# A change to a kernel

A Trainium2 kernel in raw Bass. Each change is traced through the code before it is run; then its result is given, and at the end why.

## The inputs

The reference program's inputs, by name, type and shape:

~~~text
x: float32 [32, 64, 256]
ctx_1024: float32 [32, 64, 128]
pos_1xS: int32 [1, 64]
mask_BxS_ik0: int32 [32, 64]
L0_xattn_ln_in_w: float32 [256]
L0_xattn_ln_post_attn_w: float32 [256]
L0_xattn_ln_post_cross_w: float32 [256]
L0_xattn_v_qkv: float32 [256, 768]
L0_xattn_l_qkv: float32 [256, 768]
L0_xattn_v_dense: float32 [256, 256]
L0_xattn_l_dense: float32 [256, 256]
L0_xattn_cq_w: float32 [256, 128]
L0_xattn_ckv_w: float32 [128, 256]
L0_xattn_cdense_w: float32 [128, 256]
L0_xattn_v_gate: float32 [256, 688]
L0_xattn_v_up: float32 [256, 688]
L0_xattn_v_down: float32 [688, 256]
L0_xattn_l_gate: float32 [256, 688]
L0_xattn_l_up: float32 [256, 688]
L0_xattn_l_down: float32 [688, 256]
L1_xattn_W_mem: float32 [256, 128]
L1_xattn_W_gate: float32 [256, 512]
L1_xattn_b_gate: float32 [256]
L1_xattn_norm_w: float32 [256]
~~~

## The kernel

This version passes the check below. Parts that the changes do not touch are left out, as marked.

~~~python
from contextlib import ExitStack
import numpy as np
import concourse.bass as bass
from concourse import mybir
F32 = mybir.dt.float32
F32R = mybir.dt.float32r
BF16 = mybir.dt.bfloat16
I32 = mybir.dt.int32
ALU = mybir.AluOpType
ACT = mybir.ActivationFunctionType
AX = mybir.AxisListType
P = 128
BATCH, SEQ, H = 32, 64, 256
NH, HD = 16, 16
CC, CHD = 128, 8
INTER = 688
N_TOK = BATCH * SEQ
TILES = 2
GT = TILES * P
GROUPS = N_TOK // GT
HC = H // P
NJ = 6
JW = -(-INTER // NJ)
JWS = [min(JW, INTER - j * JW) for j in range(NJ)]
PAIRS = NH // 2
EPS = 1e-6
NEG = -1.0e30
C_ID, C_ST, C_H16, C_H8, C_CAUS, C_BLK, C_ROPE, C_IOTA, C_END = np.cumsum(
    [0, P, SEQ, 4, 8, SEQ, P, 2 * HD, 1]).tolist()
# ... lines 30 to 45 left out
def xattn_kernel(nc, d, out):
    ctx = ExitStack()
    with ctx:
        def sb(name, shape, dt=F32):
            return ctx.enter_context(nc.sbuf_tensor(name, shape, dt))
        def sem(name):
# ... lines 52 to 58 stand in the diff
        w_cdense = sb("w_cdense", [P, H])
# ... lines 60 to 62 left out
        w_norm = sb("w_norm", [P, H])
        ln = sb("ln", [P, 3, HC])
        cst = sb("cst", [P, C_END])
        ident = cst[:, C_ID:C_ID + P]
# ... lines 67 to 74 stand in the diff
        route_t = sb("route_t", [P, 2, TILES * GROUPS])
        pow_eps = sb("pow_eps", [P, 2])
        x_sb = sb("x_sb", [P, TILES, H])
        xT = sb("xT", [P, HC, GT])
        xs = [[sb(f"xs_{e}{s}", [P, HC, GT], F32R) for s in ("hi", "lo")] for e in "vl"]
# ... lines 80 to 82 left out
        rstd = sb("rstd", [P, 4, TILES])
# ... lines 84 to 105 stand in the diff
        mp = [sb(f"mp{t}", [P, 2 * H]) for t in range(TILES)]
        mw = [sb(f"mw{t}", [P, P]) for t in range(TILES)]
# ... lines 108 to 115 stand in the diff
        Z = [ctx.enter_context(nc.psum_tensor(f"z_ps{t}", [P, 512], F32)) for t in range(TILES)]
        B = [ctx.enter_context(nc.psum_tensor(f"b_ps{t}", [P, 512], F32)) for t in range(TILES)]
# ... lines 118 to 129 stand in the diff
        def tl(n, t):
# ... lines 131 to 173 stand in the diff
            def load_xT(n):
# ... lines 175 to 185 left out
            def load_ctx_b(n):
                if not first(n):
                    sp.wait_ge(S["mem_ps"], tl(n, 1) - 2)
                sp.dma_start(ctxT_b[:, :], d["ctxT"][:, bass.ds(n * GT, GT)]).then_inc(S["ld_cb"], 16)
# ... lines 190 to 203 stand in the diff
            load_xT(1)
# ... lines 205 to 219 left out
        def _(act):
            for c in range(HC):
                act.dma_start(w_cq[:, c, :], d["L0_xattn_cq_w"][c * P:(c + 1) * P, :]).then_inc(S["ld_wa"], 16)
                for e, k in enumerate("vl"):
                    act.dma_start(w_dense[:, c, e, :], d[f"L0_xattn_{k}_dense"][c * P:(c + 1) * P, :]).then_inc(S["ld_wa"], 16)
            act.dma_start(w_ckv[:, :], d["L0_xattn_ckv_w"]).then_inc(S["ld_wa"], 16)
# ... lines 226 to 251 stand in the diff
                v = Y[t][:, 0:H].rearrange("p (a e k) -> p a e k", e=2, k=HD)
                for b in range(2):
                    rows = slice(b * SEQ, (b + 1) * SEQ)
                    for e in range(2):
                        act.activation(vb[t][e * SEQ:(e + 1) * SEQ, b, :, e, 0:HD], v[rows, :, e, :], ACT.Copy,
                                       scale=rstd[rows, 0, t:t + 1]).then_inc(S["vb_ready"], 1)
            def qkT(n, t):
                act.wait_ge(S["q_ps"], tl(n, t))
                act.activation(qT[t][:, :, :], Z[t][:, :].rearrange("p (g q) -> p g q", g=4), ACT.Copy).then_inc(S["qT_ready"], 1)
# ... lines 261 to 275 left out
            def cproj(n, t):
                act.wait_ge(S["ckv_ps"], tl(n, t))
                for b in range(2):
                    rows = slice(b * SEQ, (b + 1) * SEQ)
                    act.activation(qkz[t][rows, 2:4, b * SEQ:(b + 1) * SEQ],
                                   X[t][rows, 0:CC].rearrange("p (g c) -> p g c", g=2), ACT.Copy).then_inc(S["ck_ev"], 1)
                v = X[t][:, CC:2 * CC].rearrange("p (a e k) -> p a e k", e=2, k=CHD)
# ... lines 283 to 289 stand in the diff
            def cscore(n, t):
                act.wait_ge(S["csub"], tl(n, t))
                act.activation(E[t][:, :], E[t][:, :], ACT.Exp, scale=CHD ** -0.5).then_inc(S["cexp"], 1)
            def cprobT(n, t):
# ... lines 294 to 301 left out
            def miT(n, t):
                act.wait_ge(S["miT_ps"], n + 1)
                if not first(n):
                    act.wait_ge(S["gu_ps"], NJ * n)
                act.activation(ms[1][0][:, :, :], B[0][:, :].rearrange("p (c q) -> p c q", c=HC), ACT.Copy).then_inc(S["mh_ready"], 1)
# ... lines 307 to 314 stand in the diff
            def mem(n, t):
                act.wait_ge(S["mem_ps"], tl(n, t))
                act.activation(mp[t][:, :], B[t][:, :], ACT.Copy).then_inc(S["mem_ready"], 1)
            def mscore(n, t):
# ... lines 319 to 327 left out
            def gate(n, t):
                act.wait_ge(S["zb_ready"], tl(n, t))
                act.activation(z[t][:, :], z[t][:, :], ACT.Tanh, scale=0.5).then_inc(S["tz_ready"], 1)
                act.wait_ge(S["fused_ready"], tl(n, t))
# ... lines 332 to 338 stand in the diff
            dve.tensor_copy(ident_h[:, :], ident).then_inc(S["cst_ready"], 1)
# ... lines 340 to 346 stand in the diff
            dve.tensor_tensor(pos_f[:, 2, :], pos_f[:, 0, :], pos_f[:, 1, :], ALU.add).then_inc(S["pos_step"], 1)
            dve.wait_ge(S["pos_step"], 3)
            dve.tensor_scalar(pos_f[:, 0, :], pos_f[:, 2, :], 0.0, float(SEQ - 1), ALU.max, ALU.min).then_inc(S["pos_step"], 1)
# ... lines 350 to 355 left out
            dve.tensor_scalar(route_t[:, 1, :], Z[1][:, 0:TILES * GROUPS], -1.0, 1.0, ALU.mult, ALU.add).then_inc(S["route_t_ready"], 1)
            dve.wait_ge(S["ld_ln"], 16)
# ... lines 358 to 373 stand in the diff
                if not first(n):
# ... lines 375 to 379 left out
                def table(a, b):
                    return rope_r[:, t, a:b].unsqueeze(1).to_broadcast([P, 2 * NH, b - a])
# ... lines 382 to 395 stand in the diff
                dve.tensor_reduce(mx[:, t, :], s, AX.X, ALU.max).then_inc(max_ready, 1)
                dve.wait_ge(max_ready, tl(n, t))
                dve.tensor_tensor(E[t][:, :].rearrange("p (h k) -> p h k", k=SEQ), s,
                                  mx[:, t, :].unsqueeze(2).to_broadcast([P, NH, SEQ]), ALU.subtract).then_inc(sub_ready, 1)
            def score(n, t):
# ... lines 401 to 424 left out
            def cproj(n, t):
                dve.wait_ge(S["cq_ps"], tl(n, t))
                dve.wait_ge(S["r2"], tl(n, t))
                for b in range(2):
                    rows = slice(b * SEQ, (b + 1) * SEQ)
                    dve.tensor_scalar(qkz[t][rows, 0:2, b * SEQ:(b + 1) * SEQ],
                                      Y[t][rows, 0:CC].rearrange("p (g c) -> p g c", g=2),
# ... lines 432 to 438 stand in the diff
                dve.wait_ge(S["cpT_psy"], tl(n, t))
                dve.tensor_copy(pT[t][:, 4:8, :], Y[t].rearrange("p (a q) -> p a q", a=4)).then_inc(S["cpT_ready"], 1)
            def cpv(n, t):
                normed(t, n, CHD, S["cpv_ps"], S["crec"], S["catt_ready"])
            def cdense(n, t):
# ... lines 444 to 446 left out
                dve.tensor_tensor(h2[t][:, :], X[t][:, 0:H], h1[t][:, :], ALU.add).then_inc(S["h2_ready"], 1)
            def miT(n, t):
# ... lines 449 to 463 stand in the diff
                if not first(n):
                    dve.wait_ge(S["out_ready"], tl(n, t) - 2)
                routed_add(h3[t][:, :], B[t], h2[t][:, :], n, t, S["h3a"], S["h3_ready"])
            def mscore(n, t):
# ... lines 468 to 475 left out
            def gate(n, t):
# ... lines 477 to 482 stand in the diff
                                         op0=ALU.add, op1=ALU.mult).then_inc(S["gm_ready"], 1)
                dve.wait_ge(S["gm_ready"], tl(n, t))
# ... lines 485 to 504 stand in the diff
            pool.memset(pow_eps[:, 1:2], EPS).then_inc(S["small_ready"], 1)
            pool.memset(ones[:, :], 1.0).then_inc(S["small_ready"], 1)
# ... lines 507 to 549 stand in the diff
                for b in range(2):
                    rows = slice(b * SEQ, (b + 1) * SEQ)
                    pool.tensor_tensor(qkz[t][rows, :, b * SEQ:(b + 1) * SEQ],
# ... lines 553 to 558 stand in the diff
                inv_rms(2, t, n, S["ss2"], S["r3v"], S["r3"])
                pool.wait_ge(S["r3"], tl(n, t))
                if not first(n):
# ... lines 562 to 571 stand in the diff
                (sh, sl), (mh, ml) = stationary, moving
                pe.matmul(o, sh, mh, start=start, stop=False)
                pe.matmul(o, sh, ml, start=False, stop=False)
                return pe.matmul(o, sl, mh, start=False, stop=stop)
# ... lines 576 to 580 left out
            for i in range(TILES * GROUPS):
                last = pe.matmul(Z[1][:, i:i + 1], route[0:1, i * P:(i + 1) * P], ones[:, :], start=True, stop=True)
# ... lines 583 to 592 stand in the diff
# ... lines 593 to 597 left out
            def turn(n, t, groups, q_ps, k_ps):
                for g in range(groups):
# ... lines 600 to 606 stand in the diff
                pe.wait_ge(S["vb_ready"], 4 * tl(n, t))
                turn(n, t, 4, S["q_ps"], S["k_ps"])
            def score(n, t):
# ... lines 610 to 623 left out
# ... lines 624 to 640 stand in the diff
                    last = pe.transpose(Y[t][:, c * P:(c + 1) * P], att[t][:, c * P:(c + 1) * P], ident)
                last.then_inc(S["attT_ps"], 1)
            def dense(n, t):
# ... lines 644 to 663 left out
            def cqkT(n, t):
                pe.wait_ge(S["cq_ev"], 2 * tl(n, t))
                pe.wait_ge(S["ck_ev"], 2 * tl(n, t))
                turn(n, t, 2, S["cQ_ps"], S["cK_ps"])
# ... lines 668 to 674 left out
            def cprobT(n, t):
                pe.wait_ge(S["cexp"], tl(n, t))
                turn_probs(t, S["cpT_psx"], S["cpT_psy"])
# ... lines 678 to 684 stand in the diff
            def cdense(n, t):
                pe.wait_ge(S["cattT_ready"], tl(n, t))
                pe.matmul(X[t][:, 0:H], attT[t][:, 0, :], w_cdense[:, :], start=True, stop=True).then_inc(S["cdense_ps"], 1)
            def miT(n, t):
                if not first(n):
                    pe.wait_ge(S["out_ready"], 2 * n)
                for t in range(TILES):
                    pe.wait_ge(S["mi_ready"], tl(n, t))
                    for c in range(HC):
                        last = pe.transpose(B[0][:, c * GT + t * P:c * GT + (t + 1) * P], mi[t][:, c * P:(c + 1) * P], ident)
# ... lines 695 to 703 stand in the diff
                    for e in range(2):
                        for c in range(HC):
                            last = split_product(bank[0:w, g * GT:(g + 1) * GT],
                                                 [w_gu[s][:, g, e, c, j * JW:j * JW + w] for s in range(2)],
                                                 [ms[e][s][:, c, :] for s in range(2)],
                                                 start=(e == 0 and c == 0), stop=(e == 1 and c == HC - 1))
# ... lines 710 to 721 stand in the diff
                for c in range(HC):
                    last = pe.transpose(B[t][:, c * P:(c + 1) * P], h3[t][:, c * P:(c + 1) * P], ident)
# ... lines 724 to 729 stand in the diff
# ... lines 730 to 732 left out
            def mscore(n, t):
# ... lines 734 to 764 left out
        types=a["mask_BxS_ik0"].reshape(1, N_TOK), pos=a["pos_1xS"],
        W_memT=a["L1_xattn_W_mem"].T, W_gateT=a["L1_xattn_W_gate"].T, b_gate=a["L1_xattn_b_gate"], w_norm=a["L1_xattn_norm_w"],
        ln=np.stack(norms).reshape(3 * HC, P).T, consts=shape_constants(),
# ... lines 768 to 778 left out
~~~

## The check

Each version is built for the chip and then run in the instruction-level simulator with its race detector on. The run must end, and the outputs must be finite and agree with the reference within bounds. A version can fail by a data race, a semaphore race, a deadlock, NaN or inf, wrong values, a read of memory that it has not written, or a refusal by the build. The simulator fills memory that was never written with NaN and refuses most reads of bytes that still belong to an earlier tile. The race detector takes semaphore waits and drains, with what follows from them, as order. Queue order serves between TensorE's matmuls and transposes, except in the row-tile case below; on another engine it does not order a compute instruction's write after an earlier compute instruction's read, whatever the distance. It also counts as data races, when nothing orders them, two engines on one PSUM bank and 32-partition quadrant, reads included; two matmuls from different row tiles of one tiling mode into one bank and quadrant; and two Pool instructions in which different Q7 cores both read or both write the same 16 partitions, the cores being counted from each operand's start partition. A wait on an engine's compute instruction covers its earlier compute instructions. Most reads of SBUF or PSUM bytes last written under another tensor's name are refused, padding included.

## Change 1, to the kernel above

~~~diff
--- before.py
+++ after.py
@@ -52,7 +52,7 @@
             return ctx.enter_context(nc.semaphore(name))
         w_qkv = [sb(f"w_qkv_{s}", [P, 2, HC, 3 * H], F32R) for s in ("hi", "lo")]
         w_gu = [sb(f"w_gu_{s}", [P, 2, 2, HC, INTER], F32R) for s in ("hi", "lo")]
-        w_down = sb("w_down", [JW, NJ, 2, H])
+        w_down = [sb(f"w_down_{s}", [JW, NJ, 2, H], F32R) for s in ("hi", "lo")]
         w_dense = sb("w_dense", [P, HC, 2, H])
         w_cq = sb("w_cq", [P, HC, CC])
         w_ckv = sb("w_ckv", [P, 2 * CC])
@@ -67,8 +67,6 @@
         ident_h = sb("ident_h", [P, P], BF16)
         causal_h = sb("causal_h", [P, 8, SEQ], BF16)
         block_h = sb("block_h", [P, P], BF16)
-        pos_i = sb("pos_i", [SEQ, P], I32)
-        pos_f = sb("pos_f", [SEQ, 3, P])
         rope = sb("rope", [P, 2 * HD])
         route = sb("route", [P, N_TOK], BF16)
         ones = sb("ones", [1, 1], BF16)
@@ -84,22 +82,21 @@
         rope_r = sb("rope_r", [P, TILES, 2 * HD])
         qkz = [sb(f"qkz{t}", [P, 8, P]) for t in range(TILES)]
         qT = [sb(f"qT{t}", [P, 4, P]) for t in range(TILES)]
+        kc = [sb(f"kc{t}", [P, 4 * SEQ]) for t in range(TILES)]
         kT = [sb(f"kT{t}", [P, 16 * SEQ]) for t in range(TILES)]
         E = [sb(f"E{t}", [P, NH * SEQ]) for t in range(TILES)]
-        pT = [sb(f"pT{t}", [P, PAIRS, P]) for t in range(TILES)]
+        pT = [kT[t][:, :].rearrange("p (a q) -> p a q", a=PAIRS) for t in range(TILES)]
         vb = [sb(f"vb{t}", [P, 2, PAIRS, 2, HD + 1]) for t in range(TILES)]
-        cvb = [sb(f"cvb{t}", [P, 2, PAIRS, 2, CHD + 1]) for t in range(TILES)]
         mx = sb("mx", [P, TILES, NH])
         rec = sb("rec", [P, TILES, NH])
         att = [sb(f"att{t}", [P, H]) for t in range(TILES)]
         attT = [sb(f"attT{t}", [P, HC, P]) for t in range(TILES)]
         h1 = [sb(f"h1_{t}", [P, H]) for t in range(TILES)]
-        h1T = [sb(f"h1T{t}", [P, HC, P]) for t in range(TILES)]
+        h1T = attT
         h2 = [sb(f"h2_{t}", [P, H]) for t in range(TILES)]
-        mi = [sb(f"mi{t}", [P, H]) for t in range(TILES)]
         ms = [[sb(f"ms_{e}{s}", [P, HC, GT], F32R) for s in ("hi", "lo")] for e in "vl"]
         th = [sb(f"th{k}", [P, GT]) for k in range(2)]
-        hid = sb("hid", [P, NJ, GT])
+        hid = [sb(f"hid_{s}", [P, NJ, GT], F32R) for s in ("hi", "lo")]
         h3 = [sb(f"h3_{t}", [P, H]) for t in range(TILES)]
         h3T = [sb(f"h3T{t}", [P, HC, P]) for t in range(TILES)]
         ctxT_b = sb("ctxT_b", [P, GT])
@@ -108,8 +105,10 @@
         mwT = [sb(f"mwT{t}", [P, P]) for t in range(TILES)]
         mm = sb("mm", [P, TILES, 4])
         mc = [sb(f"mc{t}", [P, 2 * H]) for t in range(TILES)]
+        mi = [mc[t][:, 0:H] for t in range(TILES)]
         z = [sb(f"z{t}", [P, H]) for t in range(TILES)]
-        res = [sb(f"res{t}", [P, H]) for t in range(TILES)]
+        pos_i = h3[0][0:SEQ, 0:P].bitcast(I32)
+        pos_f = mp[0][0:SEQ, 0:3 * P].rearrange("p (a s) -> p a s", a=3)
         xy = [ctx.enter_context(nc.psum_tensor(f"xy{t}", [P, 2, 512], F32)) for t in range(TILES)]
         X = [xy[t][:, 0, :] for t in range(TILES)]
         Y = [xy[t][:, 1, :] for t in range(TILES)]
@@ -118,12 +117,12 @@
         names = """ld_cst ld_pos ld_types ld_ln ld_bias ld_wa ld_wb ld_x ld_xT ld_ca ld_cb ld_rest
             cst_ready pos_step hot_ready rope_ps rope_ready zeroed type_step route_ready route_ps route_t_ready small_ready
             wsplit_hi wsplit_lo cq_ready
-            xh_ready xl_ready xv_ready xs_ready ssx r1v r1 roper
-            qk_ps v_ps rope_a rope_b qkz_ready vb_ready q_ps k_ps qT_ready kT_ready s_ps max_ready sub_ready exp_ready
+            xh_ready xl_ready xv_hi xv_lo xs_hi xs_lo ssx r1v r1 roper
+            qk_ps v_ps rope_a rope_b qkz_ready vb_ready q_ps k_ps qT_ready kc_ready kT_ready s_ps max_ready sub_ready exp_ready
             pT_psx pT_psy pT_readyx pT_ready pv_ps rec_ready att_ready attT_ps attT_ready dense_ps h1a h1_ready ss1 r2v r2
-            h1T_ps h1T_ready cq_ps ckv_ps cq_ev ck_ev cvb_ready cQ_ps cK_ps cqT_ready ckT_ready cs_ps cmax csub cexp
+            h1T_ps h1T_ready cq_ps ckv_ps cq_ev ck_ev cvb_ready cQ_ps cK_ps cqT_ready ckc_ready ckT_ready cs_ps cmax csub cexp
             cpT_psx cpT_psy cpT_readyx cpT_ready cpv_ps crec catt_ready cattT_ps cattT_ready cdense_ps h2_ready ss2 r3v r3 mi_ready
-            miT_ps mh_ready ml_ready mv_ready ms_ready gu_ps th_ready gt_ready hid_ready down_ps h3a h3_ready h3T_ps h3T_ready
+            miT_ps mh_ready ml_ready mv_hi mv_lo ms_hi ms_lo gu_ps th_ready gt_ready hid_ready hid_hi hid_lo down_ps h3a h3_ready h3T_ps h3T_ready
             mem_ps mem_ready ms_ps mmax mmaxs mexp mrec mw_ready mwT_ps mwT_ready mc_ps mc_ready gate_ps zb_ready tz_ready gm_ready
             fused_ready ss4 r4v r4 out_ready""".split()
         S = {n: sem(n) for n in names}
@@ -131,43 +130,64 @@
             return 2 * n + t + 1
         def first(n):
             return isinstance(n, int) and n == 0
-        stage = [E[0][:, :], E[1][:, :], pT[0][:].rearrange("p a b -> p (a b)"), pT[1][:].rearrange("p a b -> p (a b)")]
+        stage = [E[0][:, :], E[1][:, :], kT[0][:, :], kT[1][:, :]]
         split = []
         for e, k in enumerate("vl"):
             for c in range(HC):
-                split.append((d[f"L0_xattn_{k}_qkv"][c * P:(c + 1) * P, :], (0, c), w_qkv[0][:, e, c, :], w_qkv[1][:, e, c, :], 3 * H))
+                split.append((d[f"L0_xattn_{k}_qkv"][c * P:(c + 1) * P, :], (0, c), w_qkv[0][:, e, c, :], w_qkv[1][:, e, c, :], P, 3 * H))
         for g, nm in enumerate(("gate", "up")):
             for e, k in enumerate("vl"):
                 for c in range(HC):
-                    split.append((d[f"L0_xattn_{k}_{nm}"][c * P:(c + 1) * P, :], (2, c), w_gu[0][:, g, e, c, :], w_gu[1][:, g, e, c, :], INTER))
+                    split.append((d[f"L0_xattn_{k}_{nm}"][c * P:(c + 1) * P, :], (2, c), w_gu[0][:, g, e, c, :], w_gu[1][:, g, e, c, :], P, INTER))
+        N_QKV = 2 * HC
+        for e, k in enumerate("vl"):
+            for j in range(0, NJ, 3):
+                if j + 3 < NJ:
+                    split.append((d[f"L0_xattn_{k}_down"][j * JW:(j + 3) * JW, :].rearrange("(j p) n -> p j n", p=JW), None,
+                                  w_down[0][:, j:j + 3, e, :], w_down[1][:, j:j + 3, e, :], JW, 3 * H))
+                else:
+                    split.append((d[f"L0_xattn_{k}_down"][j * JW:(j + 2) * JW, :].rearrange("(j p) n -> p j n", p=JW), None,
+                                  w_down[0][:, j:j + 2, e, :], w_down[1][:, j:j + 2, e, :], JW, 2 * H))
+                    split.append((d[f"L0_xattn_{k}_down"][(j + 2) * JW:INTER, :], None,
+                                  w_down[0][0:JWS[-1], j + 2, e, :], w_down[1][0:JWS[-1], j + 2, e, :], JWS[-1], H))
         NSTAGE = len(stage)
+        def staged(k):
+            _, _, hi, _, rows, cols = split[k]
+            raw = stage[k % NSTAGE][0:rows, 0:cols]
+            return raw if len(hi.shape) == 2 else raw.rearrange("p (j n) -> p j n", n=H)
         stored = [sem(f"stored{t}") for t in range(TILES)]
         wload = [sem(f"wload{k}") for k in range(NSTAGE)]
-        def order(a, b):
-            A, Bs = a is not None, b is not None
-            def both(name):
-                return [(name, a, 0), (name, a, 1)] if A else []
-            def bt(name, *tiles):
-                return [(name, b, t) for t in tiles] if Bs else []
-            steps = []
-            steps += [("xsplit", a, 0)] if A else []
-            steps += bt("miT", 0) + bt("mlp", 0) + bt("mlp", 1)
-            steps += both("qkv") + bt("mlp", 2) + both("rope") + both("qkT") + bt("mlp", 3) + both("score") + bt("mlp", 4)
-            steps += both("probT") + bt("mlp", 5) + both("pv") + bt("down", 0) + both("ctxT") + bt("down", 1) + both("dense")
-            steps += bt("h3T", 0, 1) + both("h1T") + bt("mem", 0, 1) + both("cproj") + bt("mscore", 0, 1) + both("cqkT")
-            steps += bt("attnT", 0, 1) + both("cscore") + bt("mc", 0, 1) + both("cprobT") + bt("gate", 0, 1)
-            steps += both("cpv") + both("cctxT") + both("cdense")
-            return steps
+        def order(a, b, more):
+            def A(*steps):
+                return [(name, a, t) for name, t in steps] if a is not None else []
+            def B(*steps):
+                return [(name, b, t) for name, t in steps] if b is not None else []
+            def mlp(*js):
+                return B(*[x for j in js for x in (("mlp", j), ("hid", j))])
+            def nxt(*steps):
+                return [(name, a + 1, t) for name, t in steps] if more else []
+            return (A(("qkv", 0)) + B(("miT", 0)) + A(("rope", 0), ("qkv", 1), ("rope", 1)) + mlp(0, 1) + A(("qkT", 0), ("qkT", 1))
+                    + mlp(2) + A(("score", 0)) + mlp(3) + A(("score", 1)) + mlp(4) + A(("probT", 0)) + mlp(5) + A(("probT", 1), ("pv", 0))
+                    + B(("down", 0)) + A(("pv", 1), ("ctxT", 0), ("ctxT", 1)) + B(("down", 1)) + A(("dense", 0), ("dense", 1))
+                    + B(("h3T", 0), ("h3T", 1)) + A(("h1T", 0), ("h1T", 1)) + B(("mem", 0), ("mem", 1)) + A(("cproj", 0), ("cproj", 1))
+                    + nxt(("xsplit", 0))
+                    + B(("mscore", 0), ("mscore", 1)) + A(("cqkT", 0), ("cqkT", 1)) + B(("attnT", 0), ("attnT", 1)) + A(("cscore", 0))
+                    + B(("mc", 0)) + A(("cscore", 1)) + B(("mc", 1)) + A(("cprobT", 0)) + B(("gate", 0)) + A(("cprobT", 1), ("cpv", 0))
+                    + B(("gate", 1)) + A(("cpv", 1), ("cctxT", 0), ("cctxT", 1), ("cdense", 0), ("cdense", 1)) + nxt(("xsq", 0), ("xsq", 1)))
         def run(eng, steps):
-            def one(a, b):
-                for name, n, t in order(a, b):
+            def one(a, b, more=True):
+                for name, n, t in order(a, b, more):
                     if name in steps:
                         steps[name](n, t)
+            for name, t in (("xsplit", 0), ("xsq", 0), ("xsq", 1)):
+                if name in steps:
+                    steps[name](0, t)
             one(0, None)
             one(1, 0)
-            with eng.Fori(2, GROUPS) as n:
+            with eng.Fori(2, GROUPS - 1) as n:
                 one(n, n - 1)
-            one(None, GROUPS - 1)
+            one(GROUPS - 1, GROUPS - 2, more=False)
+            one(None, GROUPS - 1, more=False)
         block = ctx.enter_context(nc.Block())
         @block.sync
         def _(sp):
@@ -190,14 +210,14 @@
             def store(n):
                 for t in range(TILES):
                     sp.wait_ge(S["out_ready"], tl(n, t))
-                    sp.dma_start(out[bass.ds(n * GT + t * P, P), :], res[t][:, :]).then_inc(stored[t], 16)
+                    sp.dma_start(out[bass.ds(n * GT + t * P, P), :], z[t][:, :]).then_inc(stored[t], 16)
             sp.dma_start(cst[:, :], d["consts"]).then_inc(S["ld_cst"], 16)
             sp.dma_start(ln[:, :, :].rearrange("p i c -> p (i c)"), d["ln"]).then_inc(S["ld_ln"], 16)
             load_xT(0)
-            for k, (src, _, _, _, cols) in enumerate(split):
+            for k, (src, _, _, _, rows, cols) in enumerate(split):
                 if k >= NSTAGE:
                     sp.wait_ge(S["wsplit_lo"], k - NSTAGE + 1)
-                sp.dma_start(stage[k % NSTAGE][:, 0:cols], src).then_inc(wload[k % NSTAGE], 16)
+                sp.dma_start(staged(k), src).then_inc(wload[k % NSTAGE], 16)
                 if k == 3:
                     load_x(0)
                     load_ctx_a(0)
@@ -226,26 +246,22 @@
             act.dma_start(w_cdense[:, :], d["L0_xattn_cdense_w"]).then_inc(S["ld_wa"], 16)
             act.dma_start(w_mem[:, :], d["W_memT"]).then_inc(S["ld_wb"], 16)
             act.dma_start(w_gate[:, :, :], d["W_gateT"].rearrange("(c p) n -> p c n", p=P)).then_inc(S["ld_wb"], 16)
-            for e, k in enumerate("vl"):
-                act.dma_start(w_down[:, 0:NJ - 1, e, :],
-                              d[f"L0_xattn_{k}_down"][0:(NJ - 1) * JW, :].rearrange("(j p) n -> p j n", p=JW)).then_inc(S["ld_wb"], 16)
-                act.dma_start(w_down[0:JWS[-1], NJ - 1, e, :], d[f"L0_xattn_{k}_down"][(NJ - 1) * JW:INTER, :]).then_inc(S["ld_wb"], 16)
             act.wait_ge(S["ld_ln"], 16)
-            for k, (_, (i, c), hi, _, cols) in enumerate(split):
+            for k, (_, norm, hi, _, _, _) in enumerate(split):
                 act.wait_ge(wload[k % NSTAGE], 16 * (k // NSTAGE + 1))
-                act.activation(hi, stage[k % NSTAGE][:, 0:cols], ACT.Copy, scale=ln[:, i, c:c + 1]).then_inc(S["wsplit_hi"], 1)
+                act.activation(hi, staged(k), ACT.Copy, scale=ln[:, norm[0], norm[1]:norm[1] + 1] if norm else 1.0).then_inc(S["wsplit_hi"], 1)
             def square_sum(src, scratch, k, t, done):
                 act.activation(scratch, src, ACT.Square, scale=H ** -0.5, accum_out=ss[:, k, t:t + 1]).then_inc(done, 1)
             def xsplit(n, t):
                 act.wait_ge(S["ld_xT"], 16 * n + 16)
                 if not first(n):
-                    act.wait_ge(S["v_ps"], tl(n, 1) - 2)
+                    act.wait_ge(S["v_ps"], 2 * n)
                 act.activation(xs[1][0][:, :, :], xT[:, :, :], ACT.Copy).then_inc(S["xh_ready"], 1)
+            def xsq(n, t):
                 act.wait_ge(S["ld_x"], 16 * n + 16)
-                for t in range(TILES):
-                    if not first(n):
-                        act.wait_ge(S["ss2"], tl(n, t) - 2)
-                    square_sum(x_sb[:, t, :], att[t][:, :], 0, t, S["ssx"])
+                if not first(n):
+                    act.wait_ge(S["h2_ready"], tl(n, t) - 2)
+                square_sum(x_sb[:, t, :], h1[t][:, :], 0, t, S["ssx"])
             def rope_v(n, t):
                 act.wait_ge(S["v_ps"], tl(n, t))
                 act.wait_ge(S["r1"], tl(n, t))
@@ -283,7 +299,7 @@
                 for b in range(2):
                     rows = slice(b * SEQ, (b + 1) * SEQ)
                     for e in range(2):
-                        act.activation(cvb[t][e * SEQ:(e + 1) * SEQ, b, :, e, 0:CHD], v[rows, :, e, :], ACT.Copy).then_inc(S["cvb_ready"], 1)
+                        act.activation(vb[t][e * SEQ:(e + 1) * SEQ, b, :, e, HD - CHD:HD], v[rows, :, e, :], ACT.Copy).then_inc(S["cvb_ready"], 1)
             def cqkT(n, t):
                 act.wait_ge(S["cQ_ps"], tl(n, t))
                 act.activation(qT[t][:, 0:2, :], Z[t][:, 0:2 * P].rearrange("p (g q) -> p g q", g=2), ACT.Copy).then_inc(S["cqT_ready"], 1)
@@ -307,8 +323,15 @@
             def mlp(n, j):
                 act.wait_ge(S["gu_ps"], NJ * n + j + 1)
                 if j >= 2:
-                    act.wait_ge(S["gt_ready"], NJ * n + j - 1)
+                    act.wait_ge(S["hid_lo"], NJ * n + j - 1)
+                elif not first(n):
+                    act.wait_ge(S["hid_lo"], NJ * n)
                 act.activation(th[j % 2][0:JWS[j], :], B[(j + 1) % 2][0:JWS[j], 0:GT], ACT.Tanh, scale=0.5).then_inc(S["th_ready"], 1)
+            def hid_hi(n, j):
+                act.wait_ge(S["hid_ready"], NJ * n + j + 1)
+                if not first(n):
+                    act.wait_ge(S["down_ps"], 2 * n)
+                act.activation(hid[0][0:JWS[j], j, :], th[j % 2][0:JWS[j], :], ACT.Copy).then_inc(S["hid_hi"], 1)
             def h3T_(n, t):
                 act.wait_ge(S["h3T_ps"], tl(n, t))
                 act.activation(h3T[t][:, :, :], B[t][:, 0:H].rearrange("p (c q) -> p c q", c=HC), ACT.Copy).then_inc(S["h3T_ready"], 1)
@@ -332,7 +355,7 @@
                 square_sum(h3[t][:, :], z[t][:, :], 3, t, S["ss4"])
             run(act, dict(xsplit=xsplit, rope=rope_v, qkT=qkT, score=score, probT=probT, ctxT=ctxT, dense=dense, h1T=h1T_,
                           cproj=cproj, cqkT=cqkT, cscore=cscore, cprobT=cprobT, cctxT=cctxT, cdense=cdense, miT=miT, mlp=mlp,
-                          h3T=h3T_, mem=mem, mscore=mscore, attnT=attnT, mc=mc_, gate=gate))
+                          hid=hid_hi, h3T=h3T_, mem=mem, mscore=mscore, attnT=attnT, mc=mc_, gate=gate, xsq=xsq))
         @block.vector
         def _(dve):
             dve.wait_ge(S["ld_cst"], 16)
@@ -340,7 +363,7 @@
             dve.tensor_copy(causal_h[:, :, :], cst[:, C_CAUS:C_CAUS + SEQ].unsqueeze(1).to_broadcast([P, 8, SEQ])).then_inc(S["cst_ready"], 1)
             dve.tensor_copy(block_h[:, :], cst[:, C_BLK:C_BLK + P]).then_inc(S["cst_ready"], 1)
             dve.wait_ge(S["ld_pos"], 32)
-            dve.tensor_copy(pos_f[:, 0, :], pos_i[:, :]).then_inc(S["pos_step"], 1)
+            dve.tensor_copy(pos_f[:, 0, :], pos_i).then_inc(S["pos_step"], 1)
             dve.wait_ge(S["pos_step"], 1)
             dve.tensor_scalar(pos_f[:, 1, :], pos_f[:, 0, :], 0.0, float(SEQ), ALU.is_lt, ALU.mult).then_inc(S["pos_step"], 1)
             dve.wait_ge(S["pos_step"], 2)
@@ -358,16 +381,29 @@
             dve.wait_ge(S["ld_wa"], 16 * 8)
             for c in range(HC):
                 dve.tensor_scalar(w_cq[:, c, :], w_cq[:, c, :], ln[:, 1, c:c + 1], None, ALU.mult).then_inc(S["cq_ready"], 1)
-            for k, (_, (i, c), hi, lo, cols) in enumerate(split):
+            for k, (_, norm, hi, lo, _, _) in enumerate(split):
                 dve.wait_ge(S["wsplit_hi"], k + 1)
-                dve.scalar_tensor_tensor(out=lo, in0=stage[k % NSTAGE][:, 0:cols], scalar=ln[:, i, c:c + 1], in1=hi.bitcast(F32),
-                                         op0=ALU.mult, op1=ALU.subtract).then_inc(S["wsplit_lo"], 1)
+                if norm:
+                    dve.scalar_tensor_tensor(out=lo, in0=staged(k), scalar=ln[:, norm[0], norm[1]:norm[1] + 1], in1=hi.bitcast(F32),
+                                             op0=ALU.mult, op1=ALU.subtract).then_inc(S["wsplit_lo"], 1)
+                else:
+                    dve.tensor_tensor(lo, staged(k), hi.bitcast(F32), ALU.subtract).then_inc(S["wsplit_lo"], 1)
+            def route_hi(n, s, v_ready, ready):
+                m = route[:, bass.ds(n * GT, GT)].unsqueeze(1).to_broadcast([P, HC, GT])
+                dve.tensor_tensor(s[0][0][:, :, :], s[1][0][:, :, :].bitcast(F32), m, ALU.mult).then_inc(v_ready, 1)
+                dve.wait_ge(v_ready, n + 1)
+                dve.tensor_tensor(s[1][0][:, :, :], s[1][0][:, :, :].bitcast(F32), s[0][0][:, :, :].bitcast(F32),
+                                  ALU.subtract).then_inc(ready, 1)
             def xsplit(n, t):
+                if first(n):
+                    dve.wait_ge(S["route_ready"], 3)
                 dve.wait_ge(S["xh_ready"], n + 1)
                 dve.tensor_tensor(xs[1][1][:, :, :], xT[:, :, :], xs[1][0][:, :, :].bitcast(F32), ALU.subtract).then_inc(S["xl_ready"], 1)
-                for t in range(TILES):
-                    dve.wait_ge(S["r1"], tl(n, t))
-                    dve.tensor_scalar(rope_r[:, t, :], rope[:, :], rstd[:, 0, t:t + 1], None, ALU.mult).then_inc(S["roper"], 1)
+                dve.wait_ge(S["xl_ready"], n + 1)
+                route_hi(n, xs, S["xv_hi"], S["xs_hi"])
+            def xsq(n, t):
+                dve.wait_ge(S["r1"], tl(n, t))
+                dve.tensor_scalar(rope_r[:, t, :], rope[:, :], rstd[:, 0, t:t + 1], None, ALU.mult).then_inc(S["roper"], 1)
             def rope_q(n, t):
                 dve.wait_ge(S["qk_ps"], tl(n, t))
                 dve.wait_ge(S["roper"], tl(n, t))
@@ -382,14 +418,12 @@
                 dve.tensor_tensor(straight, qk, table(0, HD), ALU.mult).then_inc(S["rope_a"], 1)
                 dve.tensor_tensor(turned[:, :, 0:hd2], qk[:, :, hd2:HD], table(HD, HD + hd2), ALU.mult).then_inc(S["rope_b"], 1)
                 dve.tensor_tensor(turned[:, :, hd2:HD], qk[:, :, 0:hd2], table(HD + hd2, 2 * HD), ALU.mult).then_inc(S["rope_b"], 1)
-            def expand(t, groups, heads, mask, done):
-                k = Y[t][:, 0:groups * SEQ].rearrange("p (g k) -> p g k", g=groups)
-                dve.tensor_tensor(kT[t][:, :].rearrange("p (g h k) -> p g h k", g=groups, h=heads),
-                                  k.unsqueeze(2).to_broadcast([P, groups, heads, SEQ]),
-                                  mask.unsqueeze(1).unsqueeze(3).to_broadcast([P, groups, heads, SEQ]), ALU.mult).then_inc(done, 1)
+            def compact(t, groups, done):
+                dve.tensor_reduce(kc[t][:, 0:groups * SEQ].rearrange("p (g k) -> p g k", g=groups),
+                                  Y[t][:, 0:groups * P].rearrange("p (g b k) -> p g k b", g=groups, b=2), AX.X, ALU.add).then_inc(done, 1)
             def qkT(n, t):
                 dve.wait_ge(S["k_ps"], tl(n, t))
-                expand(t, 4, 4, cst[:, C_H16:C_H16 + 4], S["kT_ready"])
+                compact(t, 4, S["kc_ready"])
             def max_sub(t, n, s_ps, max_ready, sub_ready):
                 s = xy[t][:, :, :].rearrange("p b (h k) -> p (b h) k", k=SEQ)
                 dve.wait_ge(s_ps, tl(n, t))
@@ -432,7 +466,7 @@
                                       rstd[rows, 1, t:t + 1], None, ALU.mult).then_inc(S["cq_ev"], 1)
             def cqkT(n, t):
                 dve.wait_ge(S["cK_ps"], tl(n, t))
-                expand(t, 2, 8, cst[:, C_H8:C_H8 + 8], S["ckT_ready"])
+                compact(t, 2, S["ckc_ready"])
             def cscore(n, t):
                 max_sub(t, n, S["cs_ps"], S["cmax"], S["csub"])
             def cprobT(n, t):
@@ -449,15 +483,15 @@
                 dve.wait_ge(S["mh_ready"], n + 1)
                 dve.tensor_tensor(ms[1][1][:, :, :], B[0][:, :].rearrange("p (c q) -> p c q", c=HC),
                                   ms[1][0][:, :, :].bitcast(F32), ALU.subtract).then_inc(S["ml_ready"], 1)
+                dve.wait_ge(S["ml_ready"], n + 1)
+                route_hi(n, ms, S["mv_hi"], S["ms_hi"])
             def mlp(n, j):
                 w, g, u = JWS[j], B[(j + 1) % 2][0:JWS[j], 0:GT], B[(j + 1) % 2][0:JWS[j], GT:2 * GT]
                 dve.wait_ge(S["th_ready"], NJ * n + j + 1)
-                if not first(n):
-                    dve.wait_ge(S["down_ps"], tl(n, 1) - 2)
-                dve.scalar_tensor_tensor(out=hid[0:w, j, :], in0=th[j % 2][0:w, :], scalar=1.0, in1=g,
+                dve.scalar_tensor_tensor(out=th[j % 2][0:w, :], in0=th[j % 2][0:w, :], scalar=1.0, in1=g,
                                          op0=ALU.add, op1=ALU.mult).then_inc(S["gt_ready"], 1)
                 dve.wait_ge(S["gt_ready"], NJ * n + j + 1)
-                dve.scalar_tensor_tensor(out=hid[0:w, j, :], in0=hid[0:w, j, :], scalar=0.5, in1=u,
+                dve.scalar_tensor_tensor(out=th[j % 2][0:w, :], in0=th[j % 2][0:w, :], scalar=0.5, in1=u,
                                          op0=ALU.mult, op1=ALU.mult).then_inc(S["hid_ready"], 1)
             def down(n, t):
                 dve.wait_ge(S["down_ps"], tl(n, t))
@@ -477,6 +511,8 @@
                 dve.wait_ge(S["gate_ps"], tl(n, t))
                 if n is not None and t == 0:
                     dve.wait_ge(S["ld_rest"], 16 * 2)
+                if not first(n):
+                    dve.wait_ge(stored[t], 16 * n)
                 dve.tensor_tensor(z[t][:, :], B[t][:, 0:H], b_gate[:, :], ALU.add).then_inc(S["zb_ready"], 1)
                 dve.wait_ge(S["tz_ready"], tl(n, t))
                 dve.scalar_tensor_tensor(out=z[t][:, :], in0=z[t][:, :], scalar=1.0, in1=mc[t][:, 0:H],
@@ -485,20 +521,19 @@
                 dve.scalar_tensor_tensor(out=h3[t][:, :], in0=z[t][:, :], scalar=0.5, in1=h3[t][:, :],
                                          op0=ALU.mult, op1=ALU.add).then_inc(S["fused_ready"], 1)
                 dve.wait_ge(S["r4"], tl(n, t))
-                if not first(n):
-                    dve.wait_ge(stored[t], 16 * n)
-                dve.scalar_tensor_tensor(out=res[t][:, :], in0=h3[t][:, :], scalar=rstd[:, 3, t:t + 1], in1=w_norm[:, :],
+                dve.scalar_tensor_tensor(out=z[t][:, :], in0=h3[t][:, :], scalar=rstd[:, 3, t:t + 1], in1=w_norm[:, :],
                                          op0=ALU.mult, op1=ALU.mult).then_inc(S["out_ready"], 1)
             run(dve, dict(xsplit=xsplit, rope=rope_q, qkT=qkT, score=score, probT=probT, pv=pv, dense=dense, cproj=cproj,
                           cqkT=cqkT, cscore=cscore, cprobT=cprobT, cpv=cpv, cdense=cdense, miT=miT, mlp=mlp, down=down,
-                          mscore=mscore, gate=gate))
+                          mscore=mscore, gate=gate, xsq=xsq))
         @block.gpsimd
         def _(pool):
             pool.dma_start(pos_i[:, 0:SEQ], d["pos"][0, :].partition_broadcast(SEQ)).then_inc(S["ld_pos"], 16)
             pool.dma_start(pos_i[:, SEQ:P], d["pos"][0, :].partition_broadcast(SEQ)).then_inc(S["ld_pos"], 16)
             half_tok = N_TOK // 2
+            types_raw = [qkz[k][:, :, :].rearrange("p a b -> p (a b)") for k in range(2)]
             for k in range(2):
-                pool.dma_start(kT[k][:, :].bitcast(I32), d["types"][0, k * half_tok:(k + 1) * half_tok].partition_broadcast(P)).then_inc(S["ld_types"], 16)
+                pool.dma_start(types_raw[k].bitcast(I32), d["types"][0, k * half_tok:(k + 1) * half_tok].partition_broadcast(P)).then_inc(S["ld_types"], 16)
             pool.dma_start(b_gate[:, :], d["b_gate"].partition_broadcast(P)).then_inc(S["ld_rest"], 16)
             pool.dma_start(w_norm[:, :], d["w_norm"].partition_broadcast(P)).then_inc(S["ld_rest"], 16)
             pool.memset(pow_eps[:, 0:1], -0.5).then_inc(S["small_ready"], 1)
@@ -507,43 +542,42 @@
             pool.memset(route[:, SEQ - 1:N_TOK:SEQ], 0.0).then_inc(S["route_ready"], 1)
             pool.wait_ge(S["ld_types"], 32)
             for k in range(2):
-                pool.tensor_scalar(kT[k][:, :], kT[k][:, :].bitcast(I32), 1.0, None, ALU.is_equal).then_inc(S["type_step"], 1)
+                pool.tensor_scalar(types_raw[k], types_raw[k].bitcast(I32), 1.0, None, ALU.is_equal).then_inc(S["type_step"], 1)
             pool.wait_ge(S["type_step"], 2)
             for k in range(2):
-                hot = kT[k][:, :].rearrange("p (b s) -> p b s", s=SEQ)
+                hot = types_raw[k].rearrange("p (b s) -> p b s", s=SEQ)
                 pool.tensor_tensor(route[:, k * half_tok:(k + 1) * half_tok].rearrange("p (b s) -> p b s", s=SEQ)[:, :, 0:SEQ - 1],
                                    hot[:, :, 0:SEQ - 1], hot[:, :, 1:SEQ], ALU.mult).then_inc(S["route_ready"], 1)
             pool.wait_ge(S["small_ready"], 3)
+            pool.wait_ge(S["route_ready"], 3)
             for t in range(TILES):
                 pool.memset(qkz[t][:, :, :], 0.0).then_inc(S["zeroed"], 1)
                 pool.memset(vb[t][:, :, :, :, :], 0.0).then_inc(S["zeroed"], 1)
-                pool.memset(cvb[t][:, :, :, :, :], 0.0).then_inc(S["zeroed"], 1)
-            pool.wait_ge(S["zeroed"], 3 * TILES)
+            pool.wait_ge(S["zeroed"], 2 * TILES)
             for t in range(TILES):
                 for e in range(2):
                     rows = slice(e * SEQ, (e + 1) * SEQ)
                     pool.memset(vb[t][rows, :, :, e, HD:HD + 1], 1.0).then_inc(S["zeroed"], 1)
-                    pool.memset(cvb[t][rows, :, :, e, CHD:CHD + 1], 1.0).then_inc(S["zeroed"], 1)
-                    pool.wait_ge(S["zeroed"], 3 * TILES + 4 * t + 2 * e + 2)
+                    pool.wait_ge(S["zeroed"], 2 * TILES + 2 * t + e + 1)
             def inv_rms(k, t, n, sums, mid, done):
                 pool.wait_ge(sums, tl(n, t))
                 pool.tensor_tensor(var[:, k, t:t + 1], ss[:, k, t:t + 1], pow_eps[:, 1:2], ALU.add).then_inc(mid, 1)
                 pool.wait_ge(mid, tl(n, t))
                 pool.tensor_tensor(rstd[:, k, t:t + 1], var[:, k, t:t + 1], pow_eps[:, 0:1], ALU.pow).then_inc(done, 1)
-            def parts(n, s, hi_ready, lo_ready, mv, ready):
+            def route_lo(n, s, lo_ready, v_ready, ready):
                 m = route[:, bass.ds(n * GT, GT)].unsqueeze(1).to_broadcast([P, HC, GT])
-                for k in range(2):
-                    pool.wait_ge(S["route_ready"], 3)
-                    pool.wait_ge((hi_ready, lo_ready)[k], n + 1)
-                    pool.tensor_tensor(s[0][k][:, :, :], s[1][k][:, :, :].bitcast(F32), m, ALU.mult).then_inc(mv, 1)
-                for k in range(2):
-                    pool.wait_ge(mv, 2 * n + k + 1)
-                    pool.tensor_tensor(s[1][k][:, :, :], s[1][k][:, :, :].bitcast(F32), s[0][k][:, :, :].bitcast(F32),
-                                       ALU.subtract).then_inc(ready, 1)
+                pool.wait_ge(S["route_ready"], 3)
+                pool.wait_ge(lo_ready, n + 1)
+                pool.tensor_tensor(s[0][1][:, :, :], s[1][1][:, :, :].bitcast(F32), m, ALU.mult).then_inc(v_ready, 1)
+                pool.wait_ge(v_ready, n + 1)
+                pool.tensor_tensor(s[1][1][:, :, :], s[1][1][:, :, :].bitcast(F32), s[0][1][:, :, :].bitcast(F32),
+                                   ALU.subtract).then_inc(ready, 1)
             def xsplit(n, t):
-                for t in range(TILES):
-                    inv_rms(0, t, n, S["ssx"], S["r1v"], S["r1"])
-                parts(n, xs, S["xh_ready"], S["xl_ready"], S["xv_ready"], S["xs_ready"])
+                route_lo(n, xs, S["xl_ready"], S["xv_lo"], S["xs_lo"])
+            def xsq(n, t):
+                if not first(n):
+                    pool.wait_ge(S["vb_ready"], 4 * (tl(n, t) - 2))
+                inv_rms(0, t, n, S["ssx"], S["r1v"], S["r1"])
             def rope_add(n, t):
                 pool.wait_ge(S["rope_a"], tl(n, t))
                 pool.wait_ge(S["rope_b"], 4 * n + 2 * t + 2)
@@ -553,6 +587,18 @@
                                        E[t][rows, 0:2 * H].rearrange("p (g c) -> p g c", g=8),
                                        E[t][rows, 2 * H:4 * H].rearrange("p (g c) -> p g c", g=8), ALU.add).then_inc(S["qkz_ready"], 1)
                     pool.wait_ge(S["qkz_ready"], 4 * n + 2 * t + b + 1)
+            def expand(t, groups, heads, mask, done):
+                pool.tensor_tensor(kT[t][:, :].rearrange("p (g h k) -> p g h k", g=groups, h=heads),
+                                   kc[t][:, 0:groups * SEQ].rearrange("p (g k) -> p g k", g=groups).unsqueeze(2).to_broadcast([P, groups, heads, SEQ]),
+                                   mask.unsqueeze(1).unsqueeze(3).to_broadcast([P, groups, heads, SEQ]), ALU.mult).then_inc(done, 1)
+            def qkT(n, t):
+                pool.wait_ge(S["kc_ready"], tl(n, t))
+                if not first(n):
+                    pool.wait_ge(S["cpv_ps"], tl(n, t) - 2)
+                expand(t, 4, 4, cst[:, C_H16:C_H16 + 4], S["kT_ready"])
+            def cqkT(n, t):
+                pool.wait_ge(S["ckc_ready"], tl(n, t))
+                expand(t, 2, 8, cst[:, C_H8:C_H8 + 8], S["ckT_ready"])
             def dense(n, t):
                 inv_rms(1, t, n, S["ss1"], S["r2v"], S["r2"])
             def cdense(n, t):
@@ -562,10 +608,14 @@
                     pool.wait_ge(S["miT_ps"], n)
                 pool.tensor_tensor(mi[t][:, :], h2[t][:, :], rstd[:, 2, t:t + 1].to_broadcast([P, H]), ALU.mult).then_inc(S["mi_ready"], 1)
             def miT(n, t):
-                parts(n, ms, S["mh_ready"], S["ml_ready"], S["mv_ready"], S["ms_ready"])
+                route_lo(n, ms, S["ml_ready"], S["mv_lo"], S["ms_lo"])
+            def hid_lo(n, j):
+                pool.wait_ge(S["hid_hi"], NJ * n + j + 1)
+                pool.tensor_tensor(hid[1][0:JWS[j], j, :], th[j % 2][0:JWS[j], :], hid[0][0:JWS[j], j, :].bitcast(F32),
+                                   ALU.subtract).then_inc(S["hid_lo"], 1)
             def gate(n, t):
                 inv_rms(3, t, n, S["ss4"], S["r4v"], S["r4"])
-            run(pool, dict(xsplit=xsplit, rope=rope_add, dense=dense, cdense=cdense, miT=miT, gate=gate))
+            run(pool, dict(xsplit=xsplit, xsq=xsq, rope=rope_add, qkT=qkT, cqkT=cqkT, dense=dense, cdense=cdense, miT=miT, hid=hid_lo, gate=gate))
         @block.tensor
         def _(pe):
             def split_product(o, stationary, moving, start, stop):
@@ -583,10 +633,11 @@
             last.then_inc(S["route_ps"], 1)
             def qkv(n, t):
                 cols = slice(t * P, (t + 1) * P)
-                pe.wait_ge(S["xs_ready"], 2 * n + 2)
+                pe.wait_ge(S["xs_hi"], n + 1)
+                pe.wait_ge(S["xs_lo"], n + 1)
                 if first(n):
                     pe.wait_ge(S["wsplit_lo"], 4)
-                    pe.wait_ge(S["zeroed"], 7 * TILES)
+                    pe.wait_ge(S["zeroed"], 4 * TILES)
                 else:
                     pe.wait_ge(S["h2_ready"], tl(n, t) - 2)
                 for o, a, b, done in ((X[t], 0, 2 * H, S["qk_ps"]), (Y[t][:, 0:H], 2 * H, 3 * H, S["v_ps"])):
@@ -600,7 +651,7 @@
                     last = pe.transpose(Z[t][:, g * P:(g + 1) * P], qkz[t][:, g, :], ident)
                 last.then_inc(q_ps, 1)
                 for g in range(groups):
-                    last = pe.matmul(Y[t][:, g * SEQ:(g + 1) * SEQ], qkz[t][:, groups + g, :], cst[:, C_ST:C_ST + SEQ], start=True, stop=True)
+                    last = pe.transpose(Y[t][:, g * P:(g + 1) * P], qkz[t][:, groups + g, :], ident)
                 last.then_inc(k_ps, 1)
             def qkT(n, t):
                 pe.wait_ge(S["qkz_ready"], 4 * n + 2 * t + 2)
@@ -624,17 +675,17 @@
             def probT(n, t):
                 pe.wait_ge(S["exp_ready"], tl(n, t))
                 turn_probs(t, S["pT_psx"], S["pT_psy"])
-            def apply(t, v, hd, done):
+            def apply(t, hd, done):
                 for b in range(2):
                     for a in range(PAIRS):
                         last = pe.matmul(Z[t][b * SEQ:(b + 1) * SEQ, a * 2 * (hd + 1):(a + 1) * 2 * (hd + 1)],
-                                         pT[t][:, a, b * SEQ:(b + 1) * SEQ], v[t][:, b, a, :, :].rearrange("p e k -> p (e k)"),
+                                         pT[t][:, a, b * SEQ:(b + 1) * SEQ], vb[t][:, b, a, :, HD - hd:HD + 1],
                                          start=True, stop=True)
                 last.then_inc(done, 1)
             def pv(n, t):
                 pe.wait_ge(S["pT_readyx"], tl(n, t))
                 pe.wait_ge(S["pT_ready"], tl(n, t))
-                apply(t, vb, HD, S["pv_ps"])
+                apply(t, HD, S["pv_ps"])
             def ctxT(n, t):
                 pe.wait_ge(S["att_ready"], tl(n, t))
                 for c in range(HC):
@@ -678,7 +729,7 @@
             def cpv(n, t):
                 pe.wait_ge(S["cpT_readyx"], tl(n, t))
                 pe.wait_ge(S["cpT_ready"], tl(n, t))
-                apply(t, cvb, CHD, S["cpv_ps"])
+                apply(t, CHD, S["cpv_ps"])
             def cctxT(n, t):
                 pe.wait_ge(S["catt_ready"], tl(n, t))
                 pe.transpose(Y[t][:, 0:CC], att[t][:, 0:CC], ident).then_inc(S["cattT_ps"], 1)
@@ -695,9 +746,10 @@
                 last.then_inc(S["miT_ps"], 1)
             def mlp(n, j):
                 w, bank = JWS[j], B[(j + 1) % 2]
-                pe.wait_ge(S["ms_ready"], 2 * n + 2)
+                pe.wait_ge(S["ms_hi"], n + 1)
+                pe.wait_ge(S["ms_lo"], n + 1)
                 if first(n) and j == 0:
-                    pe.wait_ge(S["wsplit_lo"], len(split))
+                    pe.wait_ge(S["wsplit_lo"], N_QKV + 4 * HC)
                 if j >= 2:
                     pe.wait_ge(S["hid_ready"], NJ * n + j - 1)
                 for g in range(2):
@@ -710,12 +762,13 @@
                 last.then_inc(S["gu_ps"], 1)
             def down(n, t):
                 if t == 0:
-                    pe.wait_ge(S["hid_ready"], NJ * n + NJ)
-                if first(n):
-                    pe.wait_ge(S["ld_wb"], 16 * 6)
+                    pe.wait_ge(S["hid_lo"], NJ * n + NJ)
+                if first(n) and t == 0:
+                    pe.wait_ge(S["wsplit_lo"], len(split))
                 for j in range(NJ):
-                    last = pe.matmul(B[t][:, :], hid[0:JWS[j], j, t * P:(t + 1) * P], w_down[0:JWS[j], j, :, :].rearrange("p e n -> p (e n)"),
-                                     start=(j == 0), stop=(j == NJ - 1))
+                    last = split_product(B[t][:, :], [hid[s][0:JWS[j], j, t * P:(t + 1) * P] for s in range(2)],
+                                         [w_down[s][0:JWS[j], j, :, :].rearrange("p e n -> p (e n)") for s in range(2)],
+                                         start=(j == 0), stop=(j == NJ - 1))
                 last.then_inc(S["down_ps"], 1)
             def h3T_(n, t):
                 pe.wait_ge(S["h3_ready"], tl(n, t))
@@ -724,6 +777,8 @@
                 last.then_inc(S["h3T_ps"], 1)
             def mem(n, t):
                 pe.wait_ge(S["ld_cb"], 16 * n + 16)
+                if first(n) and t == 0:
+                    pe.wait_ge(S["ld_wb"], 16 * 2)
                 pe.wait_ge(S["h3T_ready"], tl(n, t))
                 tok = ctxT_b[:, t * P:(t + 1) * P]
                 pe.matmul(B[t][:, 0:H], tok, w_mem[:, :], start=True, stop=True)
~~~

### Trace

1. Hunks in order.
- `w_down` becomes an F32R hi/lo pair. `pos_i`, `pos_f`, `pT`, `h1T`, `mi` become views. `cvb` and `res` go, `kc` is new, `hid` is a pair.
- Semaphores are renamed or added: `xv_hi/lo`, `xs_hi/lo`, `mv_hi/lo`, `ms_hi/lo`, `kc_ready`, `ckc_ready`, `hid_hi`, `hid_lo`.
- `split` gains six down pieces. `staged` is added and `order` is rewritten. `xsplit` and `xsq` for group a+1 move into iteration a.
- SP stores `z`. ACT drops four loads, scratches into `h1`, writes cross values into `vb`, and gains `hid_hi`.
- DVE gains `route_hi` and `compact`, and does the MLP product in `th`.
- Pool stages types in `qkz`, and gains `expand`, `route_lo`, `hid_lo`.
- PE transposes K, reads `vb` at two widths, and makes `down` a split product.

2. Split list. qkv gives 4 and gate/up 8. Down, with NJ=6, gives one piece at j=0 (rows 0:345) and two at j=3 (345:575 and 575:688), so 6 in all and 18 total. JWS is five of 115 and one of 113. PE waits 4, then `N_QKV + 4 * HC`=12, then 18. Each count covers what it reads. Stage tiles have 1024 columns against at most 768. Every unpacking has six fields. A 3-D `hi` makes `staged` 3-D, and the single 113-row piece stays 2-D.

3. Stage reuse. Pieces 16 and 17 sit in E[0] and E[1]; 14 and 15 in kT[0] and kT[1]. Could rope or `expand` overwrite them early? DVE finishes all lo parts, then waits `xl_ready`, its own later increment, before rope. Pool's `expand` waits `kc_ready` from DVE. Closed.

4. Setup views. `types_raw` is 8*128=1024 columns, equal to `half_tok`. Pool waits `route_ready` 3 before zeroing `qkz`. `zeroed` counts 4, then 5, 6, 7, 8, and PE waits 8. The half-partition memsets each wait, so no different Q7 cores overlap. `pos_f` takes 384 of `mp[0]`'s 512 columns, and `pos_i` lies in `h3[0]` under the same tensor. Both owners are rewritten only much later, through PE chains.

5. Space, since much grew. Added: 12288 (`w_down`) + 6144 (`hid`) + 2048 (`kc`) = 20480 B. Removed: 2048 (positions) + 8192 (`pT`) + 2304 (`cvb`) + 6144 (`h1T`, `mi`, `res`) = 18688 B. Net +1792. In bytes per partition: w_qkv 24576, w_gu 44032, w_down 24576, w_dense 4096, w_cq, w_ckv and w_cdense 3072, then w_mem 1024, w_gate 4096 if four chunks, b_gate and w_norm 2048, giving 107520. Constants and route add about 7630, x, xT and xs 12288, rope_r 256, qkz 8192, qT 4096, kc 2048, kT and E 16384, vb 4352, mx and rec 256: about 163020. att, attT, h1 and h2 8192, ms 8192, th 2048, hid 12288, h3 and h3T 4096, ctx 2048, mp 4096, mw and mwT 2048, mc 4096, z 2048 bring it to about 212170; small vectors take it to about 212310. The Trainium skill's SBUF page leaves about 208 KiB, 212992 B. It fits by several hundred bytes, with the declarations left out estimated.

6. `route_hi` for group n. ACT writes `xs[1][0]` after `v_ps` 2n, when PE has read group n-1. DVE waits `xh_ready` n+1, writes lo, waits `xl_ready`, multiplies, waits `xv_hi`, subtracts. Pool touches only the lo pair, after `xl_ready`. PE waits both `xs_hi` and `xs_lo`. The same shape holds for `ms`, where ACT first waits `gu_ps` 6n.

7. Moved square sum. For n'=a+1, ACT waits `h2_ready` tl(a,t), so the readers of `h1` are done. Pool waits `vb_ready` 4*tl(a,t) before replacing `rstd[:, 0]`. DVE replaces `rope_r` after `k_ps`, which followed Pool's wait on `rope_b`; its own old reads are ordered by waits, not by queue place.

8. K path. `qkz` row b*64+k holds columns b*64+c and zeros elsewhere. The transpose gives Y partition b*64+c, column b*64+k; the sum over b in `compact` equals the old product with the stacked identity. Four groups fill 512 fp32, one bank. Before it PE waits `vb_ready`, or `cq_ev` in the cross part. The reduce reads p, g, k, b in fp32 and is legal for DVE. Pool's `expand` has SBUF operands only; PSUM would be forbidden to it.

9. `pT` over `kT`. Are the scores done before probabilities land? The copies wait for PE transposes issued after the score matmuls, and the PSUM page states that matmuls complete in program order. The cross `expand` waits `ckc_ready`, behind `cK_ps`, behind `pv` on PE. The next group's expand waits `cpv_ps` tl-2. Closed both ways. `kc` is rewritten only after DVE has waited a score that needed Pool's expand.

10. `vb` at two widths. Self values use 0:16 and the one is at 16; cross values use 8:16 and read 8:17. Off-diagonal halves stay zero. ACT's cross write waits `ckv_ps`, after `pv`; its next self write waits `v_ps`, after the last `cpv`. The moving operand is now [P, 2, hd+1] against an output of 2*(hd+1) columns. Counts match at 34 and 18, and the AP is an ordinary strided one. A builder demand for equal rank would refuse it; nothing printed makes one.

11. MLP. j=0: tanh in th0, product by DVE, `hid_ready` 1, ACT hi, Pool lo, `hid_lo` 1. j=2 waits `hid_lo` 1 before reusing th0; j=5 waits 4, which covers j=3. At the next group j=0 and j=1 wait 6n. PE at j=2 waits `hid_ready` 1, so B[1] has been read. `hid_hi` waits `down_ps` 2n before overwriting `hid`, and Pool follows it. `down` waits `hid_lo` 6n+6; only its first product starts the group. Moving width is 512 in one bank.

12. `attT` serving as `h1T`: ACT writes after `h1T_ps`, later on PE than dense's reads, and `cattT` follows the cross-query matmuls. `mi` over `mc`: Pool's gate step for a-1 waits `ss4`, behind `fused_ready` and the last `mc` read, before cdense writes `mi`. ACT writes `mc` again after `mc_ps`, behind `miT`. `z` as output: ACT's scratch write precedes `r4`, and the next write waits `stored[t]` 16*n.

13. Loop ends and deadlock. GROUPS=8: prologue for 0, iterations 0 and 1, dynamic 2 to 6, then (7,6) with more=False, then (None,7). Groups 1 to 7 are each split once. Pool meets hid0 and hid1 before qkT and hid2 after, in line with DVE and ACT. `xsplit` of a+1 now precedes gate of a-1, so SP must issue `load_xT(a+1)` before `store(a-1)`. SP's loop is left out; `load_xT(1)` printed before it is consistent with that lead but does not prove it. For `xsq`, gate of a-1 comes first, so even a load behind that store can arrive.

14. Pool row halves. `rope_add` waits `qkz_ready` after each b, so the full-height `expand` that follows has no unordered Q7 overlap. `hid_lo` and `route_lo` start at partition 0. `ld_wb` now has two loads and `mem` waits 32.

15. Weighing. No certain fault stands. Left over are the unseen SP order, the narrow space margin and the 3-D moving operand. The riskiest new access, Pool writing `kT` where `pT` was read, closes on `pool.wait_ge(S["ckc_ready"], tl(n, t))` and the `cpv_ps` wait. The forecast is a pass.

Verdict before the run: it passes the check (chance of passing: 77 in 100).

### Result

The version passed the check.

## Why change 1 passed

A near version failed with a data race:

~~~text
RaceCondition: Single-core race (core 0)
WRITE(z0) without proper synchronization with prior op READ(z0) that updates stored0 to 96, but this WRITE only waited on stored0 >= 80. The prior op is SDMA packets on HWDGE queue of SP (qSPDynamicHW) engines 0,1,2,3,4,5,6,7,8,9,10,11,12,13,14,15 (#61 on engine 0).
Prior Instruction I-140 :  SP DMACopy out=[dt.float32@out_0_dram_set:R[SP_tmp_138][[256, 128], [1, 256]], R64[SP_bcreg1_lo:SP_bcreg1_hi]] in=[dt.float32@z0_set:[[256, 128], [1, 256]], R64[SP_bcreg1_lo:SP_bcreg1_hi]] queue=qSPDynamicHW mode=Copy oob_is_err=True cce_op=AluOpType.bypass single_packet=False ant_dge_precooked=True  update:S[stored0]+=16
[cut]
~~~

From that version to this one:

~~~diff
--- before.py
+++ after.py
@@ -512,4 +512,6 @@
                 if n is not None and t == 0:
                     dve.wait_ge(S["ld_rest"], 16 * 2)
+                if not first(n):
+                    dve.wait_ge(stored[t], 16 * n)
                 dve.tensor_tensor(z[t][:, :], B[t][:, 0:H], b_gate[:, :], ALU.add).then_inc(S["zb_ready"], 1)
                 dve.wait_ge(S["tz_ready"], tl(n, t))
@@ -520,6 +522,4 @@
                                          op0=ALU.mult, op1=ALU.add).then_inc(S["fused_ready"], 1)
                 dve.wait_ge(S["r4"], tl(n, t))
-                if not first(n):
-                    dve.wait_ge(stored[t], 16 * n)
                 dve.scalar_tensor_tensor(out=z[t][:, :], in0=h3[t][:, :], scalar=rstd[:, 3, t:t + 1], in1=w_norm[:, :],
                                          op0=ALU.mult, op1=ALU.mult).then_inc(S["out_ready"], 1)
~~~

Output staging moved from `res[t]` to `z[t]`, and `z[t]` is also the gate's work buffer. SP's store of group n-1 reads `z[t]`, while DVE opens group n by writing it in `dve.tensor_tensor(z[t][:, :], B[t][:, 0:H], b_gate[:, :], ALU.add)`. The wait `dve.wait_ge(stored[t], 16 * n)` now stands before that add. The later writes to `z[t]` in `gate` follow through `zb_ready`, `tz_ready`, `fused_ready` and `r4`.

The near version kept the wait before the last write only. Each store adds 16, so the store reaching 96 is group 5's. The add of group 6 had behind it only group 5's wait, 16 * 5 = 80, which is the message's ">= 80". The excerpt does not name the writing instruction; the add is likely, since it is the first printed write to `z[t]` in `gate` and the wait's position there is all that differs. In the kernel before the change the late wait sufficed, because the store read `res[t]`, written only after it.

The deciding rule is in the stated check: the race detector takes semaphore waits and drains, with what follows from them, as order; the DMA page adds that once a DMA's full increment has arrived, its data has landed. The overwrite during a store would be a real hazard on the chip; not run there.

The trace in hindsight. The forecast was right. Step 12 decided it: "the next write waits `stored[t]` 16*n", though in one clause, without saying that the gate's first add is that write. Step 15 ranked the `kT` reuse as riskiest; the near run failed on `z0`.

The space sum recounts to about 212 KB, but step 5 estimated left-out declarations, and step 13 left SP's load order open. The pass settles for the build and simulator that the space fits, that the 3-D moving operand is accepted and that SP's order does not deadlock.

To carry over. When a separate output buffer is folded into a work buffer that a DMA then stores, check that the wait on the previous store stands before the first write of the next group, not just before the final one.
